# A change to a kernel

A Trainium2 kernel in raw Bass. Each change is traced through the code before it is run; then its result is given, and at the end why.

## The inputs

The reference program's inputs, by name, type and shape:

~~~text
L0_attn_x: float32 [4, 512, 256]
L0_attn_W_xproj: float32 [96, 256]
L0_attn_W_dt: float32 [256, 64]
L0_attn_b_dt: float32 [256]
L0_attn_A_log: float32 [256, 16]
L0_attn_D_param: float32 [256]
L0_ffn_gate_w: float32 [16, 256]
L0_ffn_expert_gate_up: float32 [16, 352, 256]
L0_ffn_expert_down: float32 [16, 256, 176]
L0_ffn_shared_gate_up: float32 [1408, 256]
L0_ffn_shared_down: float32 [256, 704]
L0_ffn_shared_gate_vec: float32 [1, 256]
L1_attn_in_proj_w: float32 [1344, 256]
L1_attn_conv_w: float32 [768, 4]
L1_attn_conv_b: float32 [768]
L1_attn_dt_bias: float32 [64]
L1_attn_A_log: float32 [64]
L1_attn_D: float32 [64]
L1_attn_norm_w: float32 [512]
L1_attn_out_proj_w: float32 [256, 512]
L1_ffn_gate_w: float32 [16, 256]
L1_ffn_w1: bfloat16 [16, 176, 256]
L1_ffn_w2: bfloat16 [16, 256, 176]
L1_ffn_w3: bfloat16 [16, 176, 256]
L1_ffn_sw1: bfloat16 [352, 256]
L1_ffn_sw2: bfloat16 [256, 352]
L1_ffn_sw3: bfloat16 [352, 256]
~~~

## The kernel

This version passes the check below. Parts that the changes do not touch are left out, as marked.

~~~python
from contextlib import ExitStack
import numpy as np
import concourse.bass as bass
from concourse import mybir
F32 = mybir.dt.float32
BF16 = mybir.dt.bfloat16
F16 = mybir.dt.float16
I32 = mybir.dt.int32
U32 = mybir.dt.uint32
ALU = mybir.AluOpType
ACT = mybir.ActivationFunctionType
X = mybir.AxisListType.X
P = 128
NB, L, D = 4, 512, 256
T = NB * L
TT = T // P
KD = D // P
# ... lines 18 to 37 left out
    def done(self, ins):
        ins.then_inc(self.sem, 1)
        self.n += 1
        return self.now
# ... lines 42 to 53 left out
def _program(nc, a, out, ctx):
    def sem(name):
        return ctx.enter_context(nc.semaphore(name))
    def sb(name, shape, dt=F32, at=ctx):
        return at.enter_context(nc.sbuf_tensor(name, shape, dt))
    bank = ctx.enter_context(nc.psum_tensor("bank", [P, 8, 512], F32))
    ident = sb("ident", [P, P])
    ones = sb("ones", [P, P])
    before = sb("before", [P, P])
# ... lines 63 to 90 left out
    vec, sca, poo = Tally(sem("vec")), Tally(sem("sca")), Tally(sem("poo"))
# ... lines 92 to 159 left out
    def layernorm_tensor(pe, l, xn):
# ... lines 161 to 163 left out
        for g in range(KD * TT // 4):
# ... lines 165 to 168 left out
            for j in range(4):
                last = nc.tensor.transpose(bank[:, g % 4, j * P:(j + 1) * P], xn[:, 4 * q + j, k * P:(k + 1) * P], ident[:, :])
# ... lines 171 to 175 left out
    def clear_sums(sp):
        sp.wait_ge(consts_ready, 1)
        for to in (sum1_d, sum0_d[1]):
            sp.dma_start(to.rearrange("(t p) d -> p t d", p=P), yo[:, 0:1, :].to_broadcast([P, TT + 1, D])).then_inc(cleared, 16)
# ... lines 180 to 216 left out
    def route_by_token_tensor(pe, l, m):
        s = ly[l]
        pe.wait_ge(s.logits, 2)
        for j in range(4):
            last = nc.tensor.transpose(bank[:, 6, j * P:(j + 1) * P], m["wide"][:, j * P:(j + 1) * P], ident[:, :])
# ... lines 222 to 244 left out
    def route_scores_vector(v, l, nr, m):
# ... lines 246 to 251 left out
        if l == 0:
            vec.done(nc.vector.tensor_reduce(m["mx"], logits[:, :, 0:E], X, ALU.max))
            v.wait_ge(vec.sem, vec.now)
            nc.vector.tensor_tensor(score, logits[:, :, 0:E], m["mx"].unsqueeze(2).to_broadcast([P, TT, E]),
# ... lines 256 to 278 left out
    def route_mask_vector(v, l, K, m):
# ... lines 280 to 282 left out
        vec.done(nc.vector.tensor_tensor(score, score, m["mx"].unsqueeze(2).to_broadcast([P, TT, E]), ALU.mult))
        flat = chosen.rearrange("p t k e -> p (t k) e")
        vec.done(nc.vector.tensor_tensor(flat, m["idx"].rearrange("p t k -> p (t k)").unsqueeze(2).to_broadcast([P, TT * K, E]),
                                         iota[:, None, 0:E].to_broadcast([P, TT * K, E]), ALU.is_equal))
# ... lines 287 to 291 left out
    def route_count_vector(v, l, m):
# ... lines 293 to 300 left out
        vec.done(nc.vector.tensor_tensor(m["cmp"], incl[:, :, TT - 1:TT].to_broadcast([P, E, E]),
                                         iota128[:, None, :].to_broadcast([P, E, E]), ALU.is_gt))
# ... lines 303 to 309 left out
    def route_tiles_vector(v, l, m):
# ... lines 311 to 313 left out
        vec.done(nc.vector.tensor_tensor(m["q_cmp"], m["tile_end"].unsqueeze(1).to_broadcast([P, NT, E]),
                                         iota[:, 0:NT, None].to_broadcast([P, NT, E]), ALU.is_le))
        vec.done(nc.vector.scalar_tensor_tensor(pos, m["ntile"].unsqueeze(2).to_broadcast([P, E, TT]), float(P), pos,
# ... lines 317 to 339 left out
    def route_rows_vector(v, l, K, m, n0, n1):
        v.wait_ge(vec.sem, vec.now)
        n = n1 - n0
        vec.done(nc.vector.tensor_tensor(m["row_1h"][:, n0:n1, :], m["row_f"][:, n0:n1].unsqueeze(2).to_broadcast([P, n, P]),
                                         iota[:, None, :].to_broadcast([P, n, P]), ALU.is_equal))
    def route_tile_rows_vector(v, l, K, m, n0, n1):
# ... lines 346 to 348 left out
        vec.done(nc.vector.tensor_tensor(m["tile_1h"][:, n0:n1, :], m["tile_f"][:, n0:n1].unsqueeze(2).to_broadcast([P, n, NT]),
                                         iota[:, None, 0:NT].to_broadcast([P, n, NT]), ALU.is_equal))
    def route_token_rows_vector(v, l, K, m, t0, t1):
# ... lines 352 to 355 left out
        last = nc.vector.tensor_tensor(by_token, by_token, token_id[:, t0:t1, None].to_broadcast([P, t1 - t0, K * NT]), ALU.mult)
# ... lines 357 to 370 left out
    def route_vector(v, l, K, nr, m):
# ... lines 372 to 377 left out
        if l == 0:
            vec.done(nc.vector.tensor_reduce(m["mx"], logits[:, :, 0:E], X, ALU.max))
            v.wait_ge(vec.sem, vec.now)
            nc.vector.tensor_tensor(score, logits[:, :, 0:E], m["mx"].unsqueeze(2).to_broadcast([P, TT, E]),
# ... lines 382 to 400 left out
        vec.done(nc.vector.tensor_tensor(score, score, m["mx"].unsqueeze(2).to_broadcast([P, TT, E]), ALU.mult))
        chosen = m["chosen"]
        flat = chosen.rearrange("p t k e -> p (t k) e")
        vec.done(nc.vector.tensor_tensor(flat, idx.rearrange("p t k -> p (t k)").unsqueeze(2).to_broadcast([P, TT * K, E]),
                                         iota[:, None, 0:E].to_broadcast([P, TT * K, E]), ALU.is_equal))
# ... lines 406 to 417 left out
        vec.done(nc.vector.tensor_tensor(m["cmp"], incl[:, :, TT - 1:TT].to_broadcast([P, E, E]),
                                         iota128[:, None, :].to_broadcast([P, E, E]), ALU.is_gt))
# ... lines 420 to 426 left out
        vec.done(nc.vector.tensor_tensor(m["q_cmp"], m["tile_end"].unsqueeze(1).to_broadcast([P, NT, E]),
                                         iota[:, 0:NT, None].to_broadcast([P, NT, E]), ALU.is_le))
        v.wait_ge(vec.sem, vec.now)
        vec.done(nc.vector.tensor_reduce(m["q_sum"], m["q_cmp"], X, ALU.add))
        vec.done(nc.vector.scalar_tensor_tensor(pos, m["ntile"].unsqueeze(2).to_broadcast([P, E, TT]), float(P), pos,
# ... lines 432 to 452 left out
        vec.done(nc.vector.tensor_tensor(m["row_1h"], m["row_f"].unsqueeze(2).to_broadcast([P, n, P]),
                                         iota[:, None, :].to_broadcast([P, n, P]), ALU.is_equal))
        vec.done(nc.vector.tensor_tensor(m["tile_1h"], m["tile_f"].unsqueeze(2).to_broadcast([P, n, NT]),
                                         iota[:, None, 0:NT].to_broadcast([P, n, NT]), ALU.is_equal))
        v.wait_ge(vec.sem, vec.now)
        by_token = m["tile_1h"].rearrange("p (t k) q -> p t (k q)", k=K)
        nc.vector.tensor_tensor(by_token, by_token,
                                token_id[:, :, None].to_broadcast([P, TT, K * NT]), ALU.mult).then_inc(s.onehots, 1)
# ... lines 461 to 467 left out
        at = [0]
# ... lines 469 to 605 left out
    with ExitStack() as c0:
# ... lines 607 to 637 left out
        after = M0 + m0["words"]
# ... lines 639 to 672 left out
        def side_scalar(act, n):
# ... lines 674 to 676 left out
            elif n >= 2 * NB:
                c, hf = divmod(n - 2 * NB, 2)
                at = slice(c * 512, (c + 1) * 512)
# ... lines 680 to 683 left out
        def side_vector(v, n):
            if NB <= n < 2 * NB:
                at = slice((n - NB) * 512, (n - NB + 1) * 512)
# ... lines 687 to 698 left out
            elif n >= 2 * NB:
                c, hf = divmod(n - 2 * NB, 2)
                at = slice(c * 512, (c + 1) * 512)
# ... lines 702 to 738 left out
        def phase0_scalar(act):
# ... lines 740 to 755 left out
            for bp in range(2):
                for hf in range(2):
                    at = slice(bp * LB, (bp + 1) * LB)
                    nc.scalar.activation(dx[:, hf, at], dx[:, hf, at], ACT.Ln, bias=1.0).then_inc(z_log, 1)
        def phase0_vector(v):
# ... lines 761 to 804 left out
            for j in range(4):
                bp, hf = divmod(j, 2)
                at = slice(bp * LB, (bp + 1) * LB)
# ... lines 808 to 819 left out
        def unit_views(u):
            n, bp, hf = u // 4, u // 2 % 2, u % 2
            return n, hf, slice(bp * LB, (bp + 1) * LB)
# ... lines 823 to 826 left out
        def rows_product(pe, row, first, pair, full):
            bp = pair % 2
            for f in range(2):
                at = slice(bp * LB + f * 512, bp * LB + f * 512 + 512)
                last = nc.tensor.matmul(bank[:, first + f, :], pick[:, row:row + 1].to_broadcast([96, P]), parts[:, at],
                                        start=True, stop=True)
            last.then_inc(full, 1)
# ... lines 834 to 841 left out
        def x_transposes(pe, q):
# ... lines 843 to 845 left out
            for k in range(KD):
                last = nc.tensor.transpose(bank[:, XB, k * P:(k + 1) * P], xg[:, q % 5, k * P:(k + 1) * P], ident[:, :])
# ... lines 848 to 854 left out
        def hid_transposes(pe, q):
# ... lines 856 to 858 left out
            for h in range(2):
                last = nc.tensor.transpose(bank[0:FH, HY, h * P:(h + 1) * P], hid[:, q % 2, h * FH:(h + 1) * FH], ident[:, :])
# ... lines 861 to 1006 left out
        def sums0_load(sp):
            for k in range(2):
                sp.wait_ge(s.added[k], 16 * (NT0 // 2))
            for b in range(NB):
                rows = slice(4 * b, 4 * b + 4)
                for to, src in zip((odd_sum, x0), sum0_d[::-1]):
                    sp.dma_start(to[:, rows, :], src[b * L:(b + 1) * L, :].rearrange("(t p) d -> p t d", p=P)).then_inc(x_back[b], 16)
        def scan_out_tensor(pe):
            pe.wait_ge(s.y_ready, NT0)
            for t in range(TT):
# ... lines 1017 to 1022 left out
                nc.tensor.matmul(bank[:, XB + t % 4, 0:D], ident[:, :], odd_sum[:, t, :], start=True, stop=False)
                for hf in range(2):
                    last = nc.tensor.matmul(bank[:, XB + t % 4, hf * P:(hf + 1) * P], y[:, t // 8, hf, t % 8 * P:(t % 8 + 1) * P], ident[:, :],
# ... lines 1026 to 1032 left out
                nc.vector.tensor_tensor(x0[:, t, :], bank[:, XB + t % 4, 0:D], x0[:, t, :], ALU.add).then_inc(yT_free, 1)
                if t:
                    v.wait_ge(yT_free, t)
                    vec.done(nc.vector.bn_stats(stats[:, t - 1, :], x0[:, t - 1, :]))
            v.wait_ge(yT_free, TT)
            vec.done(nc.vector.bn_stats(stats[:, TT - 1, :], x0[:, TT - 1, :]))
    HEADS, HD, NS, C1, Q = 64, 8, 128, 768, 64
    DI = HEADS * HD
    NEVER = -1e38
    G1 = DI // P
    HP = HEADS // 2
    CH = L // Q
    PAIRS = CH // 2
    WF, WR = KD * 2 * FI + 2 * D, 3
    with ExitStack() as c1a, ExitStack() as c1:
        q1 = ly[1]
        w_in = sb("w_in", [P, KD, DI + C1], F32, c1)
        w_dt1 = sb("w_dt1", [P, KD, 2, HP], F32, c1)
        w_out = sb("w_out", [P, G1, D], F32, c1)
        norm_w = sb("norm_w", [P, G1], F32, c1)
        d_head = sb("d_head", [P, G1], F32, c1)
        conv_w = sb("conv_w", [P, C1 // P, 4], F32, c1)
        conv_b = sb("conv_b", [P, C1 // P], F32, c1)
        dt_b = sb("dt_b", [P, 2], F32, c1)
        a1 = sb("a1", [P, 2], F32, c1)
        SEG = Q + 24 + 6
        seg_l = sb("seg_l", [SEG, 2, G1, P], BF16, c1)
# ... lines 1060 to 1067 stand in the diff
        l1_c = areaD[:, 1024:2048].rearrange("p (k h t) -> p k h t", k=CH, h=2)
        e1 = areaD[:, 2048:3072].rearrange("p (h t) -> p h t", h=2)
        cT = areaD[:, 3072:4096].rearrange("p (h t) -> p h t", h=2)
        rest1 = areaD[:, 4096:5120].rearrange("p (h t) -> p h t", h=2)
        cp3 = areaD[:, 5120:6656].bitcast(BF16).rearrange("p (r k h t) -> p r k h t", r=3, k=CH, h=2)
        dtT, l1 = (z.rearrange("p k h t -> p h k t") for z in (dtT_c, l1_c))
        mm = areaD[:, 0:2048].rearrange("p (g c) -> p g c", g=4)
        hg = areaD[:, 2048:4096].rearrange("p (g t) -> p g t", g=G1)
        ex = areaD[:, 6144:7168].rearrange("p (r c) -> p r c", r=2)
        area1 = sb("area1", [P, 11776], F32, c1a)
        xn_tok1 = area1[:, 0:TT * D].rearrange("p (t d) -> p t d", t=TT)
        m1 = route_memory(area1[:, TT * D:], 1, K1, E)
        assert TT * D + m1["words"] + TT * E <= 11776
        m1["combine"] = area1[:, 11776 - TT * E:].rearrange("p (t e) -> p t e", e=E)
        F1 = -(-SI1 // P)
        wr1 = sb("wr1", [P, KD, WR_ROWS], F32, c1a)
        sg1 = sb("sg1", [P, KD, F1 * P], F32, c1a)
        su1 = sb("su1", [P, KD, F1 * P], F32, c1a)
        sd1 = sb("sd1", [P, F1, D], F32, c1a)
        shT1 = area1[:, 0:2 * F1 * 512].rearrange("p (f t) -> p f t", t=512)
        th1 = sb("th1", [P, 2, 512], F32, c1a)
        restart = sb("restart", [P, L], F32, c1a)
        c1a.close()
        cv = sb("cv", [P, 2, L], F32, c1)
        tb = sb("tb", [P, 2, L], F32, c1)
        xb = sb("xb", [P, 2, G1, L], F32, c1)
        xB = sb("xB", [P, 2, CH, 2, Q], F32, c1)
        xC = sb("xC", [P, 2, L], F32, c1)
        gz_odd = sb("gz_odd", [P, G1, L], F32, c1)
        gz = (areaD[:, 4096:6144].rearrange("p (g t) -> p g t", g=G1), gz_odd)
        sq = sb("sq", [P, G1, P], F32, c1)
        sq_sum = sb("sq_sum", [P, P], F32, c1)
        ob = sb("ob", [P, PAIRS, D + 2], F32, c1)
# ... lines 1101 to 1107 stand in the diff
                                                                areaD[:, 4096:5120], areaD[:, 5120:6144])]
        rs = sb("rs", [P, 4, PAIRS], F32, c1)
        def hk(z):
            return z.rearrange("p h (k t) -> p h k t", t=Q)
        cp_d = nc.dram_tensor("cp_d", (3, CH, NB * HP, 2 * Q), BF16).ap()
        dec_d = nc.dram_tensor("dec_d", (NB, CH, HP, 2), F32).ap()
        heads_d = [nc.dram_tensor(n, (HP, 2), F32).ap() for n in ("dt_b_d", "a_log_d")]
        heads_in, w_dt_ready, w_ssd, a_ready, consts1 = (sem(n) for n in ("heads_in", "w_dt_ready", "w_ssd", "a_ready", "consts1"))
        w_heads = sem("w_heads")
        dt_pe, dt_act, dt_dve = sem("dt_pe"), sem("dt_act"), sem("dt_dve")
        DT_TAKEN, DT_LOG, DT_E, DT_EXP = 2, 3, 4, 5
        DT_SUM, CP_READY, DT_W, W_READY = 1, 2, 3, 4
        heads_stored, dw_taken = sem("heads_stored"), sem("dw_taken")
        conv_sum, conv_tanh, conv_out, gate_th = (sem(n) for n in ("conv_sum", "conv_tanh", "conv_out", "gate_th"))
        xt_full, xt_used, st_full, s_ready, yo_full, m_ready, m_used = (
            sem(n) for n in ("xt_full", "xt_used", "st_full", "s_ready", "yo_full", "m_ready", "m_used"))
        y_tok, yt_full, y_read, hg_ready, sq_ready, ssq_in, ssq_out, x_done = (
            sem(n) for n in ("y_tok", "yt_full", "y_read", "hg_ready", "sq_ready", "ssq_in", "ssq_out", "x_done"))
        sq_summed = sem("sq_summed")
        crow_in = [sem(f"crow_in{k}") for k in range(2)]
        dec_in = [sem(f"dec_in{k}") for k in range(2)]
        ring_full = [sem(f"ring_full{k}") for k in range(2)]
        ring_free = [sem(f"ring_free{k}") for k in range(2)]
# ... lines 1131 to 1136 stand in the diff
        PARTS = 3 * (NT1 + 1)
        PIECES = [(0, "proj", n) for n in range(NPROJ)]
        for n in range(CHUNKS + 1):
            b, step = divmod(n, CH)
            if n < CHUNKS:
                PIECES.append((b, "gb", step))
            for g in range(G1):
                if n < CHUNKS:
                    PIECES.append((b, "seg", step, g))
                if b + 1 < NB and (step * G1 + g) % 3 == 1 and (step * G1 + g) // 3 < NPROJ:
                    PIECES.append((b + 1, "proj", (step * G1 + g) // 3))
            if n % 2 == 0 and n > 2:
                PIECES.append(((n - 4) // 2 // PAIRS, "out", (n - 4) // 2 % PAIRS))
        PIECES.append((NB - 1, "out", PAIRS - 1))
        AT = {name: n for n, name in enumerate(PIECES)}
        def make(pe, *name):
            k, n = AT[name] % 2, AT[name] // 2
            if n:
                pe.wait_ge(ring_free[k], n)
            return bank[:, k, :], ring_full[k]
        def take(eng, *name):
            k, n = AT[name] % 2, AT[name] // 2
            eng.wait_ge(ring_full[k], n + 1)
            return bank[:, k, :], ring_free[k]
        def taken(eng, *name):
            k, n = AT[name] % 2, AT[name] // 2
            eng.wait_ge(ring_free[k], n + 1)
        def state_of(eng, b, chunk):
            eng.wait_ge(s_ready, b * (CH - 1) + chunk)
        def group(b, step, g):
            return (b * CH + step) * G1 + g
        def proj_at(n, g, late):
            b, step = divmod(n, CH)
# ... lines 1170 to 1179 left out
        def expert_tensor(pe, n):
            q, part = divmod(n, 3)
            if part == 0 and q < NT1:
# ... lines 1183 to 1186 left out
                for k in range(KD):
                    last = nc.tensor.transpose(bank[:, eb, k * P:(k + 1) * P], xg[:, q % 4, k * P:(k + 1) * P], ident[:, :])
                last.then_inc(q1.xT_full, 1)
            if part == 1 and 1 <= q <= NT1:
                eb = EB + (q - 1) % 2
                pe.wait_ge(q1.hid_ready, q)
                for h in range(2):
                    last = nc.tensor.transpose(bank[0:FH, eb, h * P:(h + 1) * P], hid[:, (q - 1) % 2, h * FH:(h + 1) * FH], ident[:, :])
# ... lines 1195 to 1229 left out
        def expert_vector(v, n):
            q, part = divmod(n, 3)
            if part == 0 and 1 <= q <= NT1:
                par, eb = (q - 1) % 2, EB + (q - 1) % 2
                v.wait_ge(q1.tanh_ready, q)
                vec.done(nc.vector.scalar_tensor_tensor(act_t[:, par, :], act_t[:, par, :], 1.0, bank[:, eb, 0:FI], ALU.add, ALU.mult))
                v.wait_ge(vec.sem, vec.now)
                nc.vector.scalar_tensor_tensor(hid[:, par, :], act_t[:, par, :], 0.5, bank[:, eb, FI:2 * FI], ALU.mult, ALU.mult).then_inc(q1.hid_ready, 1)
# ... lines 1238 to 1241 left out
                if q >= WR:
                    sp.wait_ge(q1.y_full, q - WR + 1)
                for k in range(KD):
                    sp.dma_start(wgu_of(q, k), gu1_f[bass.ds(e, 1), k * P:(k + 1) * P, :].rearrange("e p f -> (e p) f")).then_inc(w_in_slot[q % WR], 16)
                sp.dma_start(wst[0:FH, q % WR, KD * 2 * FI:].rearrange("p (h d) -> p h d", h=2),
                             down1_f[bass.ds(e, 1), :, :].rearrange("e (h f) d -> f (e h) d", h=2)).then_inc(w_in_slot[q % WR], 16)
        def experts1_pool(pool):
            pool.wait_ge(q1.xn_stored, 32)
            for q in range(NT1 + 3):
                if q < NT1:
                    if q >= 4:
                        pool.wait_ge(q1.xT_ready, q - 3)
                    nc.gpsimd.indirect_dma_start(xg[:, q % 4, :], None, xn_d[1],
                                                 bass.IndirectOffsetOnAxis(ap=token_i[:, q:q + 1], axis=0)).then_inc(q1.gathered[q % 4], 16)
                if q >= 3:
                    scatter_add1(pool, q - 3)
        def scatter_add1(pool, q):
            pool.wait_ge(q1.y_ready, q + 1)
            if q:
                pool.wait_ge(q1.added[0], 16 * q)
            nc.gpsimd.indirect_dma_start(sum1_d, bass.IndirectOffsetOnAxis(ap=to_i[:, q:q + 1], axis=0),
                                         yo[:, q % 4, :], None, compute_op=ALU.add).then_inc(q1.added[0], 16)
        def scan1_constants(pool):
            sel = seg_l[:, :, :, :].rearrange("p s g (h t) -> p (s g) h t", t=Q)
            rows = slice(Q, SEG)
            poo.done(nc.gpsimd.memset(seg_l[:, :, :, :], 0.0))
# ... lines 1268 to 1274 stand in the diff
            poo.done(nc.gpsimd.affine_select(out=sel[0:Q], in_=sel[0:Q], compare_op=ALU.not_equal, fill=1.0,
                                             base=0, pattern=[[0, 4 * G1], [-1, Q]], channel_multiplier=1))
            by_group = crow[Q:Q + 24, :, :, :].rearrange("p s (g j) t -> p (s g) j t", j=8)
            for part in range(3):
                poo.done(nc.gpsimd.affine_select(out=by_group, in_=by_group, compare_op=ALU.not_equal, fill=-1.0,
                                                 base=-part * 8, pattern=[[0, 2 * G1], [-1, 8], [0, Q]], channel_multiplier=1))
                poo.done(nc.gpsimd.affine_select(out=sel[rows], in_=sel[rows], compare_op=ALU.not_equal, fill=1.0,
                                                 base=-(24 + 2 * part), pattern=[[0, 2 * G1], [-1, 2], [0, Q]], channel_multiplier=1))
                pool.wait_ge(poo.sem, poo.now)
            pool.sem_inc(consts1, 1)
            pool.sem_inc(consts1, 1)
        def dt_weights_pool(pool):
            poo.done(nc.gpsimd.memset(restart[:, :], 1.0))
            pool.wait_ge(poo.sem, poo.now)
            nc.gpsimd.memset(restart[:, :].rearrange("p (k t) -> p k t", t=Q)[:, :, 0:1], 0.0).then_inc(consts1, 1)
            pool.wait_ge(heads_in, 16 * 5)
            by_head = w_dt_raw.rearrange("p k (h q j u) -> p k u q h j", h=2, j=4, u=2)
            for k in range(KD):
                for u in range(2):
                    last = nc.gpsimd.tensor_copy(w_dt1[:, k, u, :].rearrange("p (g h j) -> p g h j", h=2, j=4), by_head[:, k, u, 0:4, :, :])
                    last.then_inc(w_dt_ready, 1)
        W_SSD = 16 * 6
        def head_weights(sp):
            sp.wait_ge(q1.xn_rows, 1)
            sp.dma_start(w_dt_raw, a["w_dt1"].rearrange("(k p) n -> p k n", p=P)).then_inc(heads_in, 16)
            for to, src in zip(heads_d, (a["dt_b1"], a["a_log1"])):
                for h in range(2):
                    sp.dma_start(to.rearrange("(q h j) u -> q h j u", h=2, j=4)[:, h, :, :],
                                 src[0:HP, :].rearrange("(q j u) h -> q j u h", j=4, u=2)[:, :, :, h], allow_slow_non_contiguous=True).then_inc(heads_in, 16)
        def scan1_weights(sp):
            sp.wait_ge(heads_in, 16 * 5)
            for b in range(NB):
                sp.dma_start(dt_b[b * HP:(b + 1) * HP, :], heads_d[0]).then_inc(w_heads, 16)
                sp.dma_start(a1[b * HP:(b + 1) * HP, :], heads_d[1]).then_inc(w_heads, 16)
            for to, src in ((w_in[:, :, :], a["w_in1"].rearrange("(k p) n -> p k n", p=P)),
# ... lines 1310 to 1312 left out
                sp.dma_start(to, src).then_inc(w_ssd, 16)
# ... lines 1314 to 1317 left out
        def dt_tensor(pe, hf):
# ... lines 1319 to 1321 left out
            for k in range(KD):
                for b in range(NB):
                    last = nc.tensor.matmul(bank[b * HP:(b + 1) * HP, 7, :], w_dt1[:, k, hf, :], xnT[:, k, b * L:(b + 1) * L],
# ... lines 1325 to 1356 left out
        def dt_sum_vector(v):
# ... lines 1358 to 1366 left out
            for hf in range(2):
                by_chunk = hk(cT)[:, hf]
                last = nc.vector.tensor_tensor(l1[:, hf, :, :], by_chunk[:, :, Q - 1:Q].to_broadcast([P, CH, Q]), by_chunk, ALU.subtract)
# ... lines 1370 to 1453 left out
        def dw_tensor(pe):
            pe.wait_ge(dt_dve, DT_W)
            for n, src in enumerate((dtT_c, l1_c)):
                for kk in range(CH):
                    last = nc.tensor.transpose(bank[:, 2 * n + kk // 4, (kk % 4) * P:(kk % 4 + 1) * P],
                                               src[:, kk, :, :].rearrange("p h t -> p (h t)"), ident[:, :])
                    if kk % 4 == 3:
                        last.then_inc(dt_pe, 1)
            for t in range(PAIRS):
                for hf in range(2):
                    last = nc.tensor.transpose(bank[:, 4 + t // 2, ((t % 2) * 2 + hf) * P:((t % 2) * 2 + hf + 1) * P],
                                               e1[:, hf, t * P:(t + 1) * P], ident[:, :])
# ... lines 1466 to 1482 left out
        def heads_out_sync(sp):
# ... lines 1484 to 1487 left out
            for b in range(NB):
                for hf in range(2):
                    sp.dma_start(dec_d[b].rearrange("k n h -> n k h")[:, :, hf], e1[b * HP:(b + 1) * HP, hf, Q - 1::Q],
# ... lines 1491 to 1493 left out
        def scan1_sync(sp):
            def heads_of(b):
                if b > 1:
                    state_of(sp, b - 1, 0)
                sp.dma_start(dec[:, b % 2, :, :].rearrange("p k h -> p (k h)"),
                             dec_d[b:b + 1].rearrange("b k n h -> b (k n h)").to_broadcast([P, CH * HEADS])).then_inc(dec_in[b % 2], 16)
            def crow_of(n):
                b, kk = divmod(n, CH)
                if n > 1:
                    sp.wait_ge(m_ready, group(b, kk, 0) - G1 + 1)
                for r in range(3):
                    of_b = cp_d[r, kk, b * HP:(b + 1) * HP, :]
                    sp.dma_start(seg_l[Q + 8 * r:Q + 8 * r + 8, kk % 2, :, :], of_b.rearrange("(g j) x -> j g x", j=8)).then_inc(crow_in[kk % 2], 16)
                    sp.dma_start(crow[Q + 24 + 2 * r:Q + 26 + 2 * r, kk % 2, :, :],
                                 of_b.rearrange("n (h t) -> h n t", h=2)).then_inc(crow_in[kk % 2], 16)
# ... lines 1509 to 1517 left out
            for n in range(CHUNKS + 1):
                b, step = divmod(n, CH)
                for g in range(G1):
                    for m in parts_at(n, g):
                        expert_sync(sp, m)
                    if g == 1 and 0 < n < CHUNKS - 1:
# ... lines 1524 to 1535 left out
        def scan1_tensor(pe):
# ... lines 1537 to 1540 left out
            def output(b, t):
                o, full = make(pe, b, "out", t)
                pe.wait_ge(sq_summed, b * PAIRS + t + 1)
                for g in range(G1):
                    nc.tensor.matmul(o[:, 0:D], hg[:, g, t * P:(t + 1) * P], w_out[:, g, :], start=(g == 0), stop=(g == G1 - 1))
                nc.tensor.matmul(o[:, D:D + 2], sq_sum[:, :], ones[:, 0:2], start=True, stop=True).then_inc(full, 1)
            def segment(b, step, g):
                if g == 0:
                    n = b * CH + step
                    pe.wait_ge(crow_in[step % 2], 96 * (n // 2 + 1))
                o, full = make(pe, b, "seg", step, g)
                nc.tensor.matmul(o[:, :], seg_l[:, step % 2, g, :], crow[:, step % 2, 8 * g:8 * g + 8, :].rearrange("p j t -> p (j t)"),
                                 start=True, stop=True).then_inc(full, 1)
            def project(b, m):
                o, full = make(pe, b, "proj", m)
                col = DI + CONV_ORDER[m] * P if m < 6 else (m - 6) * P
                for k in range(KD):
                    last = nc.tensor.matmul(o, w_in[:, k, col:col + P], xnT[:, k, b * L:(b + 1) * L], start=(k == 0), stop=(k == KD - 1))
                last.then_inc(full, 1)
            for m in range(NPROJ):
                project(0, m)
                for part in parts_of(m):
                    expert_tensor(pe, part)
            for n in range(CHUNKS + 1):
                b, step = divmod(n, CH)
                ob, old = divmod(n - 1, CH)
                par = b % 2
                at = slice(step * Q, (step + 1) * Q)
                if n < CHUNKS:
                    if step == 0:
                        pe.wait_ge(conv_out, b * 6 + 6)
# ... lines 1572 to 1590 stand in the diff
                    if n:
                        if g == 0 and old % 2 == 0 and ob * PAIRS + old // 2:
                            pe.wait_ge(y_read, ob * PAIRS + old // 2)
                        pe.wait_ge(m_ready, group(ob, old, g) + 1)
                        at_t = g * P + (old % 2) * Q
                        for u in range(2):
                            for c in range(4):
                                j = 2 * c + u
                                window = xq[:, old % 2, 4 * g + c, :, :, :].rearrange("p z h d -> p (z h d)")[:, u * 16:u * 16 + 32]
                                last = nc.tensor.matmul(bank[32 * c:32 * c + 32, YB, at_t:at_t + Q], window, mm[:, g, j * Q:(j + 1) * Q],
                                                        start=(old % 2 == 0 and g == 0 and u == 0), stop=False)
                        last.then_inc(m_used, 1)
                    m = proj_at(n, g, 0)
                    if m is not None:
                        project(b + 1, m)
                    for part in parts_at(n, g):
                        expert_tensor(pe, part)
                if n % 2 == 0 and n:
                    pair = (n - 2) // 2
                    pe.wait_ge(y_tok, pair + 1)
                    half = slice(0, P) if pair % PAIRS else slice(Q, P)
                    for g in range(G1):
                        last = nc.tensor.matmul(bank[:, YB, g * P + half.start:(g + 1) * P], ys[half, g * P:(g + 1) * P], ident[half, half],
                                                start=False, stop=(g == G1 - 1))
                    last.then_inc(yt_full, 1)
# ... lines 1616 to 1625 stand in the diff
            act.wait_ge(w_ssd, W_SSD)
            act.wait_ge(dt_dve, W_READY)
            act.wait_ge(heads_stored, HEADS_STORED)
            def tanh_of(b, n):
                act.wait_ge(conv_sum, b * 6 + n + 1)
                nc.scalar.activation(tb[:, n % 2, :], cv[:, n % 2, :], ACT.Tanh).then_inc(conv_tanh, 1)
            def squares(b, t):
                act.wait_ge(hg_ready, b * PAIRS + t + 1)
                nc.scalar.activation(sq[:, :, :], hg[:, :, t * P:(t + 1) * P], ACT.Square).then_inc(sq_ready, 1)
            def output(b, t):
                o, free = take(act, b, "out", t)
                if b:
                    act.wait_ge(x_done, b * PAIRS)
                nc.scalar.activation(ob[:, t, :], o[:, 0:D + 2], ACT.Copy).then_inc(free, 1)
            def norm(b):
                act.wait_ge(ssq_in, b + 1)
                sca.done(nc.scalar.activation(rs[:, 1, :], rs[:, 0, :], ACT.Ln))
                act.wait_ge(sca.sem, sca.now)
                nc.scalar.activation(rs[:, 2, :], rs[:, 1, :], ACT.Exp, scale=-0.5).then_inc(ssq_out, 1)
            def projected(b, m):
                o, free = take(act, b, "proj", m)
                if m < 6:
                    j = CONV_ORDER[m]
                    if b * 6 + m >= 2:
                        act.wait_ge(conv_out, b * 6 + m - 1)
                    nc.scalar.activation(xpad[:, m % 2, 3:], o, ACT.Copy)
# ... lines 1652 to 1667 left out
            for n in range(CHUNKS + 1):
                b, step = divmod(n, CH)
                if n < CHUNKS:
                    o, free = take(act, b, "gb", step)
                    if step != 1 and n:
                        state_of(act, b, max(step - 1, 0))
                    nc.scalar.activation(gb[:, step % 2, :], o[:, 0:Q + P], ACT.Copy).then_inc(free, 1)
                if n % 2 == 0 and n > 2:
                    squares((n - 4) // 2 // PAIRS, (n - 4) // 2 % PAIRS)
                for g in range(G1):
                    if n < CHUNKS:
# ... lines 1679 to 1688 left out
                    if n < CHUNKS and n > CH and step == 3 and g == 1:
# ... lines 1690 to 1705 left out
        def scan1_vector(v):
# ... lines 1707 to 1712 left out
            def silu_of(b, n):
# ... lines 1714 to 1719 left out
                else:
                    to = xb[:, b % 2, j, :] if j < G1 else xC[:, b % 2, :]
                    last = nc.vector.scalar_tensor_tensor(to, tb[:, n % 2, :], 1.0, cv[:, n % 2, :], ALU.add, ALU.mult)
                last.then_inc(conv_out, 1)
            def products(b, step, g):
                taken(v, b, "seg", step, g)
                if b * CH + step:
                    v.wait_ge(m_used, group(b, step, g) - G1 + 1)
                nc.vector.tensor_tensor(mm[:, g, :].rearrange("p (j t) -> p j t", t=Q), ex[:, g % 2, :].rearrange("p (j t) -> p j t", t=Q),
                                        gb[:, step % 2, 0:Q].unsqueeze(1).to_broadcast([P, 8, Q]), ALU.mult).then_inc(m_ready, 1)
            def gated(b, t):
                at = slice(t * P, (t + 1) * P)
                v.wait_ge(yt_full, b * PAIRS + t + 1)
                for g in range(G1):
                    last = nc.vector.scalar_tensor_tensor(hg[:, g, at], xb[:, b % 2, g, at], d_head[:, g:g + 1], bank[:, YB, g * P:(g + 1) * P],
                                                          ALU.mult, ALU.add)
                last.then_inc(y_read, 1)
            def gate(b, t):
                at = slice(t * P, (t + 1) * P)
# ... lines 1739 to 1746 left out
            def mean_square(b):
                taken(v, b, "out", PAIRS - 1)
                nc.vector.tensor_scalar(rs[:, 0, :], ob[:, :, D], 1.0 / DI, EPS, ALU.mult, ALU.add).then_inc(ssq_in, 1)
# ... lines 1750 to 1763 left out
                nc.vector.tensor_tensor(xs, xs, rows1[b], ALU.add).then_inc(q1.y_sum, 1)
            def convolve(b, m):
                j = CONV_ORDER[m]
                taken(v, b, "proj", m)
                for i in range(3):
                    last = nc.vector.scalar_tensor_tensor(cv[:, m % 2, :], xpad[:, m % 2, i:i + L], conv_w[:, j, i:i + 1],
                                                          cv[:, m % 2, :], ALU.mult, ALU.add)
                    if i < 2:
                        step_done(last)
                last.then_inc(conv_sum, 1)
            def gate_silu(b, g):
                o, free = take(v, b, "proj", 6 + g)
                v.wait_ge(gate_th, b * G1 + g + 1)
                nc.vector.scalar_tensor_tensor(gz[b % 2][:, g, :], tb[:, g % 2, :], 1.0, o, ALU.add, ALU.mult).then_inc(free, 1)
            for m in range(NPROJ):
                if 0 < m <= 6:
                    silu_of(0, m - 1)
                if m < 6:
                    convolve(0, m)
                else:
                    gate_silu(0, m - 6)
                for part in parts_of(m):
                    expert_vector(v, part)
            for n in range(CHUNKS + 1):
                b, step = divmod(n, CH)
                ob_, old = divmod(n - 1, CH)
# ... lines 1790 to 1796 stand in the diff
                if n % 2 and n > 1:
                    gated((n - 3) // 2 // PAIRS, (n - 3) // 2 % PAIRS)
                m = proj_at(n, 0, 1)
                if m is not None and m >= 6:
                    gate_silu(b + 1, m - 6)
                if n < CHUNKS:
                    v.wait_ge(xt_full, n + 1)
# ... lines 1804 to 1811 stand in the diff
                    taken(v, b, "gb", step)
                for g in range(G1):
                    for part in parts_at(n, g):
                        expert_vector(v, part)
                    if n < CHUNKS:
                        products(b, step, g)
                    m = proj_at(n, g, 3)
                    if m is not None and m < 6:
                        silu_of(b + 1, m)
                    m = proj_at(n, g, 1)
                    if m is not None and m < 6:
                        convolve(b + 1, m)
                    if m is not None and m >= 6 and g:
                        gate_silu(b + 1, m - 6)
                    if g == 2 and n % 2 == 0 and n > 2:
                        sum_squares((n - 4) // 2 // PAIRS, (n - 4) // 2 % PAIRS)
                    if n < CHUNKS and n > CH and step == 3 and g == 0:
                        mean_square(b - 1)
                    if n < CHUNKS and n > CH and step == 3 and g == 3:
                        add_scan1(b - 1)
# ... lines 1832 to 1850 stand in the diff
            gate(NB - 1, PAIRS - 1)
            add_experts(0)
            sum_squares(NB - 1, PAIRS - 1)
            add_experts(1)
            mean_square(NB - 1)
            add_experts(2)
            add_scan1(NB - 1)
            add_experts(NB - 1)
        def constants(pool):
            def credit(semaphore, n):
                pool.sem_inc(semaphore, n)
            for q in ly:
                credit(q.sh_free, 2)
            for l in range(2):
                credit(ly[l].sh_pfree, SH_BANKS[l])
            poo.done(nc.gpsimd.memset(ident[:, :], 0.0))
            poo.done(nc.gpsimd.memset(ones[:, :], 1.0))
            poo.done(nc.gpsimd.memset(not_first[:, :, :], 1.0))
            poo.done(nc.gpsimd.memset(yo[:, 0, :], 0.0))
            poo.done(nc.gpsimd.memset(pick[:, :], 0.0))
            pool.wait_ge(poo.sem, poo.now)
            poo.done(nc.gpsimd.affine_select(out=ident[:, :], in_=ident[:, :], compare_op=ALU.not_equal, fill=1.0,
                                             base=0, pattern=[[-1, P]], channel_multiplier=1))
            poo.done(nc.gpsimd.affine_select(out=before[:, :], in_=ones[:, :], compare_op=ALU.is_gt, fill=0.0,
                                             base=0, pattern=[[1, P]], channel_multiplier=-1))
            poo.done(nc.gpsimd.memset(not_first[:, :, 0:1], 0.0))
            for part in range(3):
                poo.done(nc.gpsimd.affine_select(out=pick[:, 0:2 * N0], in_=pick[:, 0:2 * N0], compare_op=ALU.not_equal, fill=1.0,
                                                 base=-part * 2 * N0, pattern=[[-1, 2 * N0]], channel_multiplier=1))
                pool.wait_ge(poo.sem, poo.now)
            poo.done(nc.gpsimd.iota(iota[:, :], [[1, P]], base=0, channel_multiplier=0, allow_small_or_imprecise_dtypes=True))
            poo.done(nc.gpsimd.iota(iota128[:, :], [[P, E]], base=0, channel_multiplier=0, allow_small_or_imprecise_dtypes=True))
            poo.done(nc.gpsimd.iota(past_end[:, :], [[0, 1]], base=T + 1, channel_multiplier=1, allow_small_or_imprecise_dtypes=True))
            poo.done(nc.gpsimd.iota(token_id[:, :], [[P, TT]], base=1, channel_multiplier=1, allow_small_or_imprecise_dtypes=True))
            pool.wait_ge(poo.sem, poo.now)
# ... lines 1886 to 1895 left out
        def load0_sync(sp):
# ... lines 1897 to 1908 left out
            full = SI0 // P
            sp.dma_start(sd0[:, 0:full, :], a["sdown0"][0:full * P, :].rearrange("(f p) d -> p f d", p=P)).then_inc(s.w_shared, 16)
            sp.dma_start(sd0[0:SI0 - full * P, full, :], a["sdown0"][full * P:, :]).then_inc(s.w_shared, 16)
# ... lines 1912 to 1929 left out
        def load1_pool(pool):
# ... lines 1931 to 1934 left out
            full = SI1 // P
            pool.dma_start(sd1[:, 0:full, :], a["sdown1"][0:full * P, :].rearrange("(f p) d -> p f d", p=P)).then_inc(q1.w_shared, 16)
            pool.dma_start(sd1[0:SI1 - full * P, full, :], a["sdown1"][full * P:, :]).then_inc(q1.w_shared, 16)
# ... lines 1938 to 1999 left out
def kernel(**inputs):
# ... lines 2001 to 2008 left out
    DI, HEADS = 512, 64
# ... lines 2010 to 2013 left out
    arrays = dict(
# ... lines 2015 to 2023 left out
        w_in1=last_first(proj[:-HEADS]),
        w_dt1=last_first(np.repeat(by_half(proj[-HEADS:])[:, None], 3, axis=1).reshape(6 * 32, D)),
        w_out1=last_first(g["L1_attn_out_proj_w"]), norm_w=columns(g["L1_attn_norm_w"]),
        d_head=columns(np.repeat(g["L1_attn_D"], DI // HEADS)),
# ... lines 2028 to 2038 left out
~~~

## The check

Each version is built for the chip and then run in the instruction-level simulator with its race detector on. The run must end, and the outputs must be finite and agree with the reference within bounds. A version can fail by a data race, a semaphore race, a deadlock, NaN or inf, wrong values, a read of memory that it has not written, or a refusal by the build. The simulator fills memory that was never written with NaN and refuses most reads of bytes that still belong to an earlier tile.

## Change 1, to the kernel above

~~~diff
--- before.py
+++ after.py
@@ -1060,8 +1060,8 @@
         xpad = sb("xpad", [P, 2, 3 + L], F32, c1)
         crow = sb("crow", [SEG, 2, HP, Q], BF16, c1)
         xq = sb("xq", [P, 2, HP // 2, 3, 2, HD], F32, c1)
-        xd = sb("xd", [P, 2, HP, 2, HD], F32, c1)
-        w_dt_raw = xd[:, :, :, :, :].rearrange("p a n h d -> p (a n h d)")[:, 0:KD * 6 * HP].rearrange("p (k n) -> p k n", k=KD)
+        xd = sb("xd", [P, 2, HP, HD], F32, c1)
+        w_dt_raw = xd[:, :, :, :].rearrange("p a n d -> p (a n d)")[:, 0:KD * 6 * HP].rearrange("p (k n) -> p k n", k=KD)
         wst = sb("wst", [P, WR, WF], F32, c1)
         areaD = sb("areaD1", [P, 7168], F32, c1)
         dtT_c = areaD[:, 0:1024].rearrange("p (k h t) -> p k h t", k=CH, h=2)
@@ -1101,7 +1101,7 @@
         dw = sb("dw", [P, 2, CH, NB, HP], F32, c1)
         ecn = sb("ecn", [P, PAIRS, NB, HP, 2], F32, c1)
         dec = sb("dec", [P, 2, CH, HEADS], F32, c1)
-        S = sb("S", [P, DI], F32, c1)
+        S = sb("S", [P, 2, DI], F32, c1)
         gb = sb("gb", [P, 2, Q + P], F32, c1)
         ys = sb("ys", [P, DI], F32, c1)
         rows1 = [z.rearrange("p (t d) -> p t d", d=D) for z in (xb[:, 0, 0:2, :].rearrange("p g t -> p (g t)"), xb[:, 0, 2:4, :].rearrange("p g t -> p (g t)"),
@@ -1131,6 +1131,8 @@
         w_in_slot = [sem(f"w_in_slot{k}") for k in range(WR)]
         rows_in = [sem(f"rows_in{b}") for b in range(NB)]
         ST, XT, CS, YB, EB = 2, 5, 3, 4, 6
+        XT_COL = HP * HD
+        st_sum = bank[:, ST:ST + 6, :].rearrange("p (a b) c -> p a b c", b=XT - ST)[:, :, 0, 0:XT_COL].rearrange("p h (n d) -> p h n d", d=HD)
         CONV_ORDER = (4, 5, 0, 1, 2, 3)
         NPROJ = len(CONV_ORDER) + G1
         CHUNKS = NB * CH
@@ -1268,7 +1270,6 @@
             poo.done(nc.gpsimd.memset(crow[0:Q + 24, :, :, :], 0.0))
             poo.done(nc.gpsimd.memset(xpad[:, :, 0:3], 0.0))
             poo.done(nc.gpsimd.memset(xq[:, :, :, :, :, :], 0.0))
-            poo.done(nc.gpsimd.memset(xd[:, :, :, :, :], 0.0))
             pool.wait_ge(poo.sem, poo.now)
             poo.done(nc.gpsimd.affine_select(out=crow[0:Q, :, :, :], in_=crow[0:Q, :, :, :], compare_op=ALU.is_ge, fill=NEVER,
                                              base=0, pattern=[[0, 2 * HP], [1, Q]], channel_multiplier=-1))
@@ -1572,19 +1573,24 @@
                     o, full = make(pe, b, "gb", step)
                     both_b = xB[:, par, step, :, :].rearrange("p r t -> p (r t)")
                     nc.tensor.matmul(o[:, 0:Q], both_b, xC[:, par, at], start=True, stop=True)
-                    nc.tensor.matmul(o[:, Q:Q + P], both_b, ident[:, :], start=True, stop=True).then_inc(full, 1)
+                    nc.tensor.transpose(o[:, Q:Q + P], both_b, ident[:, :]).then_inc(full, 1)
                     if n:
                         pe.wait_ge(xt_used, n)
                     for g in range(G1):
                         for hf in range(2):
-                            last = nc.tensor.matmul(bank[hf * Q:hf * Q + Q, XT, g * Q:(g + 1) * Q], xb[:, par, g, at],
+                            last = nc.tensor.matmul(bank[hf * Q:hf * Q + Q, XT, XT_COL + g * Q:XT_COL + (g + 1) * Q], xb[:, par, g, at],
                                                     ident[:, :].rearrange("p (n h d) -> p n h d", h=2, d=HD)[:, :, hf, :], start=True, stop=True)
                     last.then_inc(xt_full, 1)
                 if n < CHUNKS and step:
                     taken(pe, b, "gb", old)
                     pe.wait_ge(xt_used, n)
-                    nc.tensor.matmul(bank[:, ST, :], gb[:, old % 2, Q:Q + P], xd[:, old % 2, :, :, :].rearrange("p n h d -> p (n h d)"),
-                                     start=True, stop=True).then_inc(st_full, 1)
+                    if step > 1:
+                        state_of(pe, b, old)
+                    for hf, to in enumerate((ST, XT)):
+                        r = slice(hf * Q, (hf + 1) * Q)
+                        last = nc.tensor.matmul(bank[:, to, 0:XT_COL], gb[r, old % 2, Q:Q + P], xd[r, old % 2, :, :].rearrange("p n d -> p (n d)"),
+                                                start=True, stop=True)
+                    last.then_inc(st_full, 1)
                 for g in range(G1):
                     if n < CHUNKS:
                         segment(b, step, g)
@@ -1616,10 +1622,12 @@
                 if n % 2 == 0 and n > 2:
                     pair = (n - 4) // 2
                     output(pair // PAIRS, pair % PAIRS)
-                if n < CHUNKS and step:
+                if n < CHUNKS and step % 2:
                     state_of(pe, b, step)
-                    r = (step % 2) * Q
-                    nc.tensor.matmul(bank[r:r + Q, CS, :], xC[:, par, at], S[:, :], start=True, stop=True).then_inc(yo_full, 1)
+                    for kk in range(max(step - 1, 1), step + 1):
+                        r = (kk % 2) * Q
+                        last = nc.tensor.matmul(bank[r:r + Q, CS, :], xC[:, par, kk * Q:(kk + 1) * Q], S[:, kk % 2, :], start=True, stop=True)
+                    last.then_inc(yo_full, 1)
             output(NB - 1, PAIRS - 1)
         def scan1_scalar(act):
             act.wait_ge(consts1, 2)
@@ -1790,7 +1798,7 @@
                 if n % 2 == 0 and n:
                     t = (n - 2) // 2 % PAIRS
                     half = slice(0, P) if t else slice(Q, P)
-                    v.wait_ge(yo_full, ob_ * (CH - 1) + old)
+                    v.wait_ge(yo_full, ob_ * PAIRS + t + 1)
                     nc.vector.tensor_tensor(ys[half, :].rearrange("p (h d) -> p h d", d=HD), bank[half, CS, :].rearrange("p (h d) -> p h d", d=HD),
                                             ecn[half, t, ob_, :, :].rearrange("p n h -> p (n h)").unsqueeze(2).to_broadcast([half.stop - half.start, HEADS, HD]),
                                             ALU.mult).then_inc(y_tok, 1)
@@ -1804,8 +1812,8 @@
                     for z in range(2):
                         for hf in range(2):
                             r = slice(hf * Q, (hf + 1) * Q)
-                            x_half = bank[r, XT, 0:HP * HD].rearrange("p (a u d) -> p a u d", u=2, d=HD)
-                            to = (xq[r, step % 2, :, 0:3:2, hf, :], xd[r, step % 2, :, hf, :].rearrange("p (a u) d -> p a u d", u=2))[z]
+                            x_half = bank[r, XT, XT_COL:2 * XT_COL].rearrange("p (a u d) -> p a u d", u=2, d=HD)
+                            to = (xq[r, step % 2, :, 0:3:2, hf, :], xd[r, step % 2, :, :].rearrange("p (a u) d -> p a u d", u=2))[z]
                             last = nc.vector.tensor_tensor(to, x_half, dw[r, z, step, b, :].rearrange("p (a u) -> p a u", u=2).unsqueeze(3)
                                                            .to_broadcast([Q, HP // 2, 2, HD]), ALU.mult)
                     last.then_inc(xt_used, 1)
@@ -1832,19 +1840,20 @@
                     if g == 1 and n < CHUNKS and step > 1:
                         if step == 2:
                             v.wait_ge(dec_in[b % 2], 16 * (b // 2 + 1))
-                        v.wait_ge(yo_full, b * (CH - 1) + old)
+                        v.wait_ge(yo_full, b * PAIRS + step // 2)
                         state_of(v, b, old)
-                        s3 = S[:, :].rearrange("p (h d) -> p h d", d=HD)
-                        decayed = vec.done(nc.vector.tensor_tensor(s3, s3, dec[:, b % 2, old, :].unsqueeze(2).to_broadcast([P, HEADS, HD]), ALU.mult))
+                        s_new, s_old = (S[:, k % 2, :].rearrange("p (h d) -> p h d", d=HD) for k in (step, old))
+                        decayed = vec.done(nc.vector.tensor_tensor(s_new, s_old, dec[:, b % 2, old, :].unsqueeze(2).to_broadcast([P, HEADS, HD]), ALU.mult))
                     if g == 2 and n < CHUNKS and step:
                         v.wait_ge(st_full, b * (CH - 1) + old + 1)
+                        s_sum = S[:, step % 2, :].rearrange("p (n h d) -> p h n d", h=2, d=HD)
                         if step > 1:
                             v.wait_ge(vec.sem, decayed)
-                            nc.vector.tensor_tensor(S[:, :], S[:, :], bank[:, ST, :], ALU.add).then_inc(s_ready, 1)
+                            nc.vector.tensor_tensor(s_sum, s_sum, st_sum, ALU.add).then_inc(s_ready, 1)
                         else:
                             if b:
-                                v.wait_ge(yo_full, b * (CH - 1))
-                            nc.vector.tensor_copy(S[:, :], bank[:, ST, :]).then_inc(s_ready, 1)
+                                v.wait_ge(yo_full, b * PAIRS)
+                            nc.vector.tensor_copy(s_sum, st_sum).then_inc(s_ready, 1)
                 if n % 2 and n > 1:
                     gate((n - 3) // 2 // PAIRS, (n - 3) // 2 % PAIRS)
             gated(NB - 1, PAIRS - 1)
~~~

### Trace

1. Hunks, in order.
- `xd` shrinks to [P,2,32,8], 512 fp32 per partition; `w_dt_raw` takes its first 384.
- `S` becomes [P,2,512].
- New `XT_COL` = 256 and `st_sum`, a view over banks from `ST`.
- The `xd` memset goes.
- The gb identity matmul becomes a transpose; the XT matmuls move to columns 256..511 of bank 5.
- The state matmul becomes two K=64 matmuls into banks 2 and 5, columns 0..255, with a new `state_of(pe, b, old)`.
- The CS matmuls (bank 3) run at odd steps only, with one `yo_full` increment per pair.
- Vector: `yo_full` counts recast, `x_half` moved, `xd` written without `hf`, decay from one `S` slot into the other, add and copy from `st_sum`.

2. Shapes. `KD * 6 * HP` = 384 ≤ 512 fits. `bank[:, 2:8, :]` split with b=3 gives a=2; index 0 picks banks 2 and 5, so `st_sum` is [P,2,32,8], h=0 in bank 2 and h=1 in bank 5. `s_sum` views `S` as (n h d) in the order p h n d, the old layout of `xd`'s columns, so `dec` still matches. The add has one PSUM input. The Trainium skill, "Advanced Engine Details and Errata", states that one instruction on trn2 may read several banks. SBUF nets zero: `xd` loses 2 KiB, `S` gains 2 KiB.

3. Removed memset. The old `xd` needed zeros in the off-diagonal blocks. Now z=1 writes `xd[r, step % 2, :, :]` for both halves, all 128 partitions and 256 columns, before `xt_used`; the state matmul reads slot `old % 2` after `pe.wait_ge(xt_used, n)`. Does the overwrite of `w_dt_raw` lose its order? The reads are pool copies counted by `w_dt_ready`; the vector write follows `xt_full`, far after the dt matmuls that consume `w_dt1`. The pool's `wait_ge(poo.sem, poo.now)` stays. Every byte read is written first.

4. Transpose. `both_b` is [128,128] fp32 and the output is [128,128] fp32 in the ring bank; `both_b.T @ ident` is the same value. Legal for TensorE.

5. Row tiles. hf=0 uses partitions 0..63 of `gb` and `xd`, writing bank 2; hf=1 uses 64..127, writing bank 5. Both operands start on the same partition, and the two row tiles target different banks. The neighbour before is the XT group, also in bank 5 but in full-row mode, followed by waits. Nothing accumulates in bank 5, so `start=True` clearing bits harms nothing. The values equal the old block-diagonal product, provided `both_b` holds B twice (r=2), as the old form also needed.

6. `yo_full` counts. Increments come at steps 1,3,5,7: 4 per batch = PAIRS. The `ys` read at n=2 waits 1 (step 1 wrote rows 64..127 only, and t=0 reads that half); n=4 waits 2 (step 3, kk=2,3); n=8 has ob_=0, t=3, waits 4; n=32 waits 16. The decay at step 2 waits 1, step 3 waits 1, step 4 waits 2, step 7 waits 3. Step 4 overwrites slot 0, last read by CS at step 3 (count 2). Step 3 overwrites slot 1, last read by CS at step 1 (count 1). The copy at step 1 of batch b waits 4b. All match. CS at step 3 overwrites bank 3 after `state_of(pe, b, 3)`, raised by vector after the `ys` read of n=2, and `pe.wait_ge(y_tok, pair + 1)` at n=2 precedes it too.

7. Bank 2 and the state columns. At even steps PE no longer waits on `state_of` at the end, so `state_of(pe, b, old)` orders the new state matmul after the vector add of step `old`. At step 1 of batch b>0 the last add (n−2, step 7) is covered by PE's `state_of(pe, b-1, 7)` at step 7. Deadlock? The add of step `old` needs `st_full` of iteration n−1, already issued. Closed.

8. Bank 5 now holds two users: XT columns 256..511 and state columns 0..255. The Trainium skill, "PSUM — Partial Sum Buffer", states that two engines on the same bank and quadrant collide even at disjoint columns, and that guards must be per bank.
Question: can the state matmul at n write bank 5 while vector reads `x_half` at n? At n=1, PE issues the XT matmuls, `last.then_inc(xt_full, 1)` brings it to 2, then `taken(pe, b, "gb", old)` (gb of step 0, long done) and `pe.wait_ge(xt_used, n)`, value 1, which was already met before the XT group. The hf=1 matmul then writes `bank[:, 5, 0:256]` on all 128 partitions. Vector, on `v.wait_ge(xt_full, n + 1)`, reads `bank[r, XT, 256:512]` in four instructions and only then raises `xt_used` to 2. PE waits for 1, not 2. Both accesses are released by the same XT group, and nothing orders them against each other. For step>1 `state_of(pe, b, old)` refers to iteration n−1 and does not help. The write and the read share bank 5 in every quadrant at every n with step ≥ 1.

9. Second question: the XT matmuls of n+1 against the vector read of `st_sum` at n. The XT group at n+1 waits `xt_used` ≥ n+1, raised before the g loop of n; the add comes later, at g==2. For odd n, PE's `state_of(pe, b, step)` at the end of n orders it. For even n, say n=2, that wait is gone, and `state_of(pe, b, old)` at n=3 stands after the XT group. PE waits on `m_ready` in n=2 concern old groups only; `y_tok` precedes the add. The scalar `state_of(act, b, max(step - 1, 0))` for gb of step 3 comes after that piece is made, and ring waits reach only pieces of step 2, whose consumers at lines 1679 to 1688 are left out. No printed line closes this second overlap on bank 5.

10. The gb slot: scalar writes `gb[:, step % 2]` after `state_of(act, b, step - 1)`, which follows the state matmul that read it. Unchanged and sound.

11. Weighing. Shapes, counts, initialisation and values hold, and no wait cycle appears. The fault of step 8 is unordered on every schedule and first arises at n=1 of the layer-1 scan: a TensorE write and a VectorE read of bank 5 at disjoint columns. Step 9 follows at n=2/3. The bytes are disjoint, so the verdict rests on the bank rule; the forecast is a PSUM bank conflict reported as a data race.

Verdict before the run: it fails with a data race (chance of passing: 30 in 100).

### Result

The version failed with a data race.

~~~text
PsumBankConflict: PSUM bank conflict (core 0): DVE READ(bank) and the earlier PE WRITE(bank) both use PSUM bank 5, partitions 0-31, and nothing orders them: the earlier instruction is PE instruction #1442 and engine DVE is only synchronized with PE instructions through #1440.
Prior Instruction I-12948 :  PE Matmult out=[dt.float32@bank_set+2560:[[4096, 128], [1, 256]]] in=[dt.float32@xd_set+32768:[[512, 64], [1, 256]], dt.float32@gb_set+24640:[[384, 64], [1, 128]]] start_tensor_calc=True stop_tensor_calc=True tile_size=(64, 128) tile_position=(64, 0)  update:S[st_full]++1
Current Instruction I-17559 : DVE TensorTensor wait:S[xt_full]>=2 out=[dt.float32@xq_set+768:[[1536, 64], [48, 16], [32, 2], [1, 8]]] in=[dt.float32@bank_set+2816:[[4096, 64], [1, 256]], dt.float32@dw_set+128:[[2048, 64], [1, 32], [0, 8]]] op=AluOpType.mult 
~~~

## Trying a fix

Step 8 found this fault: PE #1442 is the state matmul at tile_position (64, 0), released by `xt_used` at n, while the DVE read waits only `xt_full` >= 2. Step 9's overlap on bank 5 is mended too, by waiting for the add before the XT group.

~~~diff
--- before.py
+++ after.py
@@ -1577,4 +1577,6 @@
                     if n:
                         pe.wait_ge(xt_used, n)
+                    if step > 1:
+                        state_of(pe, b, old)
                     for g in range(G1):
                         for hf in range(2):
@@ -1584,7 +1586,5 @@
                 if n < CHUNKS and step:
                     taken(pe, b, "gb", old)
-                    pe.wait_ge(xt_used, n)
-                    if step > 1:
-                        state_of(pe, b, old)
+                    pe.wait_ge(xt_used, n + 1)
                     for hf, to in enumerate((ST, XT)):
                         r = slice(hf * Q, (hf + 1) * Q)
~~~

The count n + 1 puts the state writes after all four `x_half` reads, and `state_of` now precedes both users of bank 5. Neither wait should close a cycle: the reads need only the XT group already issued, and the add needs `st_full` of the previous iteration. The remaining risks are a left-out wait and the read of banks 2 and 5 being counted against banks 3 and 4. A pass is likely. Chance of passing: 85 in 100.

The patched version passed the check.

The run confirms that the two waits give an order the check accepts; the version was not run on a chip. The patch cures the fault and keeps the whole change. It gives up the overlap of the state matmuls with the four `x_half` reads, also for the hf=0 matmul, which writes bank 2 and needed no such wait. The moved `state_of` was not tested alone, so step 9's overlap is not proven.

## Why change 1 failed

The Trainium skill, "PSUM — Partial Sum Buffer", gives the rule: two engines on one bank and quadrant collide even at disjoint columns, with `PSUM_COLLISION` and mostly wrong reads. A chip would be harmed whenever the two overlap. The original kernel sent the state matmul to `ST` alone, so bank 5 had no such writer and a wait for `xt_used` at n, which covers `xd`, was enough.

The trace in hindsight. Step 8 decided it, and it holds. The result settles the doubt of step 11: disjoint columns of one bank do count as a conflict. The second overlap of step 9 was not reported by a run; it rested on left-out ring consumers, and the patched version orders it by the earlier `state_of`. Step 3 (order after the `w_dt_raw` reads) and step 5 (`both_b` holding B twice) also rested on left-out lines; the patched version keeps both unchanged.

To carry over. When a change packs a second matmul output into free columns of a PSUM bank that VectorE or ScalarE reads or writes, check that each matmul write is ordered through semaphores against every access by those engines to that bank and quadrant, in the same trip and across trips, not only against accesses to the same columns.
